# A change to a kernel

A Trainium2 kernel in raw Bass. Each change is traced through the code before it is run; then its result is given, and at the end why.

## The inputs

From the reference program:

~~~python
kernel_name = 'mk_xattn_ffn_d1_seqx_r8_09ea27'
~~~

The reference program's inputs, by name, type and shape:

~~~text
x: float32 [16, 64, 256]
ctx_2048: float32 [16, 64, 256]
L0_xattn_w: float32 [256]
L0_xattn_u: float32 [256]
L0_ffn_gate_w: float32 [256, 32]
L0_ffn_w_gate: float32 [32, 256, 96]
L0_ffn_w_up: float32 [32, 256, 96]
L0_ffn_w_down: float32 [32, 96, 256]
~~~

## The kernel

This version passes the check below. Parts that the changes do not touch are left out, as marked.

~~~python
from contextlib import ExitStack
import concourse.bass as bass
from concourse import mybir
F32 = mybir.dt.float32
F32R = mybir.dt.float32r
BF16 = mybir.dt.bfloat16
ALU = mybir.AluOpType
ACT = mybir.ActivationFunctionType
AX = mybir.AxisListType
P = 128
TOP = 8
EPS = 1e-5
LIMIT = 60.0
SEED = 2.0 ** -56
class Chain:
    def __init__(self, engine, sem):
        self.engine, self.sem, self.count, self.turn = engine, sem, 0, None
    def add(self, instruction):
        self.count += 1
        instruction.then_inc(self.sem, 1)
        return self.count if self.turn is None else self.turn * self.per_turn + self.count
    def wait(self, value):
        self.engine.wait_ge(self.sem, value)
    def link(self, instruction):
        self.wait(self.add(instruction))
    def enter(self, turn, per_turn):
        self.turn, self.per_turn, self.entered = turn, per_turn, self.count
    def leave(self, turns):
        assert self.count - self.entered == self.per_turn, (self.count - self.entered, self.per_turn)
        self.count += (turns - 1) * self.per_turn
        self.turn = None
class Unit:
    def __init__(self, n, tile, tiles, slot, norms, capped):
        self.n, self.tile, self.tiles, self.slot = n, tile, tiles, slot
        self.first_norm, self.second_norm = norms or (None, None)
        self.capped = capped
def program(nc, x, ctx_in, decay, bonus, gate_w, w_gate, w_up, w_down, out):
    NB, S, C = x.shape
    E, _, INTER = w_gate.shape
    T = NB * S
    TILES = T // P
    HALF = T // 2
    HT = TILES // 2
    KT = C // P
    BPT = P // S
    NT = 2
    SP1 = S + 1
    CAP = 2 * (T * TOP // E)
    FT = E * INTER // P
    EG = 4
    GT = EG * INTER // P
    GF = EG * INTER
    GROUPS = E // EG
    assert GT * P == GF and CAP >= HALF and KT == 2 and GROUPS % 2 == 0
    PART = KT * GF
# ... lines 56 to 62 left out
    with ExitStack() as stack:
        def sb(name, shape, dt=F32):
            return stack.enter_context(nc.sbuf_tensor(name, shape, dt))
        def sem(name):
            return stack.enter_context(nc.semaphore(name))
# ... lines 68 to 74 left out
        table_in, table_out = sb("table_in", [P, 1]), sb("table_out", [P, 1])
        neg_half = sb("neg_half", [P, HT])
        decay_sb = sb("decay_sb", [P, KT])
        bonus_sb = sb("bonus_sb", [P, KT])
# ... lines 79 to 85 left out
        gate_lo = sb("gate_lo", [P, KT, E], F32R)
        x_sb = sb("x_sb", [P, TILES, C])
        ctx_sb = sb("ctx_sb", [P, HT, C])
        ctx_tile = sb("ctx_tile", [P, 1, C])
        x1 = sb("x1", [P, TILES, C])
        h_hi = sb("h_hi", [P, KT, T], F32R)
        h_lo = sb("h_lo", [P, KT, T], F32R)
        route = sb("route", [3 * E, T], BF16)
        counts = sb("counts", [P, E])
        def sets(name, shape, dt=F32):
            return [sb(f"{name}{i}", shape(n), dt) for i, n in enumerate((NT, NT, 1))]
        PAIRS = BPT * KT
        stats, mv = sets("stats", lambda n: [P, n, 6]), sets("mv", lambda n: [P, n, 2])
        var, rstd = sets("var", lambda n: [P, n]), sets("rstd", lambda n: [P, n])
        normed = sets("normed", lambda n: [P, n, C])
        keys, values = (sets(name, lambda n: [P, n * PAIRS, SP1]) for name in ("keys", "values"))
        state = sets("state", lambda n: [P, 2, n * PAIRS, SP1])
        num, den = (sets(name, lambda n: [P, n * PAIRS, S]) for name in ("num", "den"))
        inv = [sb(f"inv{i}", [P, NT * PAIRS, S]) for i in range(2)]
        mixed = sets("mixed", lambda n: [P, KT * n * P])
        def route_sets(name, shape, dt=F32):
            return [sb(f"{name}{i}", shape(n), dt) for i, n in enumerate((HT, 1))]
        expd, replaced, rank, wts, rest = (
            route_sets(name, lambda n: [P, n, E]) for name in ("expd", "replaced", "rank", "wts", "rest"))
        top, neg_max = route_sets("top", lambda n: [P, n, TOP]), route_sets("neg_max", lambda n: [P, n])
        top_sum = route_sets("top_sum", lambda n: [P, 2, n])
        mask = route_sets("mask", lambda n: [P, n, E], BF16)
        parts = route_sets("parts", lambda n: [P, n, 3 * E], BF16)
        tile_hi = sb("tile_hi", [P, KT, P], F32R)
        tile_lo = sb("tile_lo", [P, KT, P], F32R)
# ... lines 116 to 124 left out
        bank = [stack.enter_context(nc.psum_tensor(f"bank{i}", [P, 512], F32)) for i in range(8)]
# ... lines 126 to 134 left out
        x_landed = [sem(f"x_landed{i}") for i in range(3)]
# ... lines 136 to 139 left out
        pool_chain, dve_chain, act_chain = sem("pool_chain"), sem("dve_chain"), sem("act_chain")
# ... lines 141 to 144 left out
        var_ready, rstd_ready = sem("var_ready"), sem("rstd_ready")
        k_normed, k_turned, v_turned = sem("k_normed"), sem("k_turned"), sem("v_turned")
        keys_ready, den_ready, inv_ready = sem("keys_ready"), sem("den_ready"), sem("inv_ready")
        mixed_ready, mixed_turned = sem("mixed_ready"), sem("mixed_turned")
        h_normed, h_turned, h_hi_ready, h_lo_ready = sem("h_normed"), sem("h_turned"), sem("h_hi_ready"), sem("h_lo_ready")
# ... lines 150 to 157 left out
        first_units = [Unit(n, NT * n, NT, n, (n, n + 3), False) for n in range(2)]
        LATER = HT
        def later(n):
            return Unit(n, n + 2, 1, 2, (n * 2, n * 2 + 1), True)
        early = Unit(2, HT, 1, 2, (2, 5), True)
        first_routed = Unit(0, 0, HT, 0, None, False)
        early_routed = Unit(1, HT, 1, 1, None, True)
        def later_routed(n):
            return Unit(n - 1, n + 2, 1, 1, None, True)
        ROUTED = 1 + LATER
        TURNS = GROUPS // 2
        STEPS = GROUPS * GT
        TURN_STEPS = 2 * GT
        def raw_parts(slot, part):
            r = raw[slot][:, part, :]
            if part < 2:
                return r.rearrange("p (e k i) -> p k e i", e=EG, k=KT)
            return r
        def split_view(w, slot, part):
            v = w[slot][:, part, :]
            if part < 2:
                return v.rearrange("p (k e i) -> p k e i", e=EG, k=KT)
            return v
        def up_weight(w, slot, part, k, j):
            at = k * GF + j * P
            return w[slot][:, part, at:at + P]
        def down_weight(w, slot, j, m):
            return w[slot][:, 2, j * C:(j + 1) * C].rearrange("p (c k) -> p k c", k=KT)[:, m, :]
        block = stack.enter_context(nc.Block())
        @block.sync
        def _(sp):
            sp.dma_start(x_sb[:, 0:1, :], xt[:, 0:1, :]).then_inc(x_landed[0], 16)
            sp.dma_start(x_sb[:, NT:2 * NT, :], xt[:, NT:2 * NT, :]).then_inc(x_landed[1], 16)
            sp.dma_start(ctx_sb[:, NT:2 * NT, :], ct[:, NT:2 * NT, :]).then_inc(ctx_landed[1], 16)
            sp.dma_start(x_sb[:, HT:, :], xt[:, HT:, :]).then_inc(x_landed[2], 16)
            def load(slot, group):
                experts = bass.ds(group * EG, EG)
                for part, w in ((0, wg_dram), (1, wu_dram)):
                    sp.dma_start(raw[slot][:, part, :].rearrange("p (e n) -> p e n", e=EG),
                                 w[:, experts, :]).then_inc(raw_landed[slot], 16)
                sp.dma_start(raw[slot][:, 2, :].rearrange("p (n c) -> p n c", n=GT),
                             wd_dram[:, bass.ds(group * GT, GT), :]).then_inc(raw_landed[slot], 16)
            sp.dma_start(ctx_tile[:], ct[:, HT:HT + 1, :]).then_inc(tile_landed, 16)
            load(0, 0)
            load(1, 1)
            def load_context(n):
                sp.wait_ge(v_turned, n)
                sp.dma_start(ctx_tile[:], ct[:, bass.ds(n + 2, 1), :]).then_inc(tile_landed, 16)
            def reload(half, slot, it, group):
                done = it * 6 + (half * GROUPS + slot + 1) * 3
                sp.wait_ge(w_hi_ready, done)
                sp.wait_ge(w_lo_ready, done)
                load(slot, group)
# ... lines 211 to 219 left out
            for quarter in range(4):
                sp.wait_ge(out_ready, quarter + 1)
                tiles = slice(quarter * NT, (quarter + 1) * NT)
                sp.dma_start(ot[:, tiles, :], x1[:, tiles, :]).then_inc(out_stored, 16)
            sp.wait_ge(out_stored, 64)
        @block.gpsimd
        def _(pool):
            pool.sem_inc(t_lo_ready, 1)
            chain = Chain(pool, pool_chain)
            pool.memset(ident[:], 0.0)
            pool.memset(ident_bf[:], 0.0)
            pool.memset(expert3[:], 0.0)
            pool.memset(zeros_bf[:], 0.0)
            pool.memset(ones_bf[:], 1.0)
            chain.link(pool.memset(earlier[:], 1.0))
            pool.affine_select(out=ident[:], in_=ident[:], compare_op=ALU.not_equal, fill=1.0, base=0,
                               pattern=[[-1, P]], channel_multiplier=1).then_inc(consts_ready, 1)
            pool.affine_select(out=ident_bf[:], in_=ident_bf[:], compare_op=ALU.not_equal, fill=1.0, base=0,
                               pattern=[[-1, P]], channel_multiplier=1)
            pool.affine_select(out=earlier[:], in_=earlier[:], compare_op=ALU.is_gt, fill=0.0, base=0,
                               pattern=[[1, P]], channel_multiplier=-1)
            for part in range(3):
                chain.link(pool.affine_select(out=expert3[:], in_=expert3[:], compare_op=ALU.not_equal, fill=1.0,
                                              base=-part * E, pattern=[[-1, E]], channel_multiplier=1))
            pool.memset(neg_half[:], -0.5).then_inc(consts_ready, 1)
            def split_low(slot, part, group):
                pool.wait_ge(w_hi_ready, group * 3 + part + 1)
                if not isinstance(group, int) or group >= 2:
                    pool.wait_ge(down_done, (group - 1) * GT + 2)
                pool.tensor_tensor(split_view(wlo, slot, part), raw_parts(slot, part),
                                   split_view(whi, slot, part).bitcast(F32), ALU.subtract).then_inc(w_lo_ready, 1)
            pool.wait_ge(consts_ready, 2)
            def power(u, norm):
                pool.wait_ge(var_ready, norm + 1)
                pool.tensor_tensor(rstd[u.slot][:], var[u.slot][:], neg_half[:, 0:u.tiles], ALU.pow).then_inc(rstd_ready, 1)
            def keep_low(u):
                pool.wait_ge(h_lo_ready, u.n + 1)
                pool.tensor_copy(h_lo[:, :, bass.ds(u.tile * P, P)], tile_lo[:].bitcast(F32)).then_inc(h_lo_kept, 1)
            for u in (*first_units, early):
                power(u, u.first_norm)
            for part in range(3):
                split_low(0, part, 0)
            for u in first_units:
                power(u, u.second_norm)
            power(early, early.second_norm)
            def product_low(n, k):
                pool.wait_ge(t_hi_ready, n + 2)
                pool.wait_ge(down_done, n + 1)
                pool.tensor_tensor(t_lo[k % 2][:], t_sb[:], t_hi[k % 2][:].bitcast(F32), ALU.subtract).then_inc(t_lo_ready, 1)
            def turn(half, it, front, back, final=False):
                for k in range(TURN_STEPS):
                    if not final or k < TURN_STEPS - 1:
                        product_low(it * TURN_STEPS + (half * STEPS + k), k)
                    if front and k == 0:
                        power(front, front.first_norm)
                    if front and k == 5:
                        power(front, front.second_norm)
                    ahead = k // GT + 1
                    if ahead == 1 or not final:
                        split_low(ahead % 2, k % GT, it * 2 + (half * GROUPS + ahead))
                    if back and k == 0:
                        keep_low(back)
            with pool.Fori(0, TURNS - 1) as it:
                turn(0, it, later(it + 3), later(it + 2))
            turn(0, TURNS - 1, None, later(TURNS + 1))
            with pool.Fori(0, TURNS - 1) as it:
                turn(1, it, None, None)
            turn(1, TURNS - 1, None, None, final=True)
        @block.scalar
        def _(act):
            act.dma_start(x_sb[:, 1:NT, :], xt[:, 1:NT, :]).then_inc(x_landed[0], 16)
            act.dma_start(decay_sb[:], decay.rearrange("(p k) -> p k", k=KT)).then_inc(small_landed, 16)
            act.dma_start(bonus_sb[:], bonus.rearrange("(p k) -> p k", k=KT)).then_inc(small_landed, 16)
            act.dma_start(ctx_sb[:, 0:NT, :], ct[:, 0:NT, :]).then_inc(ctx_landed[0], 16)
            act.dma_start(gate_sb[:], gate_w.rearrange("(p k) e -> p k e", k=KT)).then_inc(gate_landed, 16)
            act.sem_inc(t_hi_ready, 1)
            act.sem_inc(silu_fetched, 1)
            chain = Chain(act, act_chain)
            def decay_factors():
                act.wait_ge(small_landed, 32)
                act.wait_ge(zeroed, 1)
                for n, table in zip((NT, 1), factors):
                    for k in range(KT):
                        rows = table[:, k * n * BPT:(k + 1) * n * BPT, 1:]
                        nc.scalar.activation(rows, rows, ACT.Exp, bias=decay_sb[:, k:k + 1]).then_inc(factors_ready, 1)
                act.wait_ge(shift_ready, 1)
                nc.scalar.activation(gain[:], near[:], ACT.Exp).then_inc(factors_ready, 1)
            def exps(u):
                act.wait_ge(k_turned if u.slot < 2 else v_turned, u.n + 1)
                per, cols = u.tiles * BPT, u.tiles * P
                for k in range(KT):
                    fr = k_ps[u.slot][:, k * cols:(k + 1) * cols].rearrange("p (b s) -> p b s", s=S)
                    last = nc.scalar.activation(keys[u.slot][:, k * per:(k + 1) * per, 1:], fr, ACT.Exp,
                                                bias=shift[:, k:k + 1])
                last.then_inc(keys_ready, 1)
            def invert():
                for u in first_units:
                    act.wait_ge(den_ready, u.n + 1)
                    chain.link(nc.scalar.activation(inv[u.slot][:], den[u.slot][:], ACT.Ln))
                    nc.scalar.activation(inv[u.slot][:], inv[u.slot][:], ACT.Exp, scale=-1.0).then_inc(inv_ready, 1)
            def spread_experts():
                act.wait_ge(consts_ready, 2)
                nc.scalar.activation(spread[:], expert3[:, :, None].to_broadcast([3 * E, E, INTER]), ACT.Copy).then_inc(tables_ready, 1)
            def take_h(u):
                act.wait_ge(h_turned, u.n + 1)
                cols = u.tiles * P
                fr = h_ps[u.slot][:, 0:KT * cols].rearrange("p (k t) -> p k t", k=KT)
                if u.slot < 2:
                    at = u.tile * P
                    nc.scalar.activation(h_hi[:, :, at:at + cols], fr, ACT.Copy).then_inc(h_hi_ready, 1)
                else:
                    nc.scalar.activation(tile_hi[:], fr, ACT.Copy).then_inc(h_hi_ready, 1)
                    act.wait_ge(h_hi_ready, u.n + 1)
                    nc.scalar.activation(h_hi[:, :, bass.ds(u.tile * P, P)], tile_hi[:].bitcast(F32), ACT.Copy)
            def route_exps(u):
                act.wait_ge(max_ready, u.n + 1)
                for t in range(u.tiles):
                    last = nc.scalar.activation(expd[u.slot][:, t, :], logits_ps[u.slot][:, t * E:(t + 1) * E], ACT.Exp,
                                                bias=neg_max[u.slot][:, t:t + 1])
                last.then_inc(expd_ready, 1)
            def take_route(u):
                act.wait_ge(parts_turned, u.n + 1)
                cols = u.tiles * P
                fr = parts_ps[u.slot][0:3 * E, 0:cols]
                nc.scalar.activation(route[:, bass.ds(u.tile * P, cols)], fr, ACT.Copy).then_inc(route_ready, 1)
            def fetch_silu(n):
                act.wait_ge(silu_fetched, n + 1)
                nc.scalar.activation(table_out[:], table_in[:], ACT.Silu).then_inc(silu_fetched, 1)
            def split_high(slot, part, group):
                act.wait_ge(raw_landed[slot], group * 24 + (48 - slot * 24))
                if not isinstance(group, int) or group >= 2:
                    act.wait_ge(down_done, (group - 1) * GT + 2)
                nc.scalar.activation(split_view(whi, slot, part), raw_parts(slot, part), ACT.Copy).then_inc(w_hi_ready, 1)
            nc.scalar.preload_act_table_set("natural_log_exp_and_others")
            decay_factors()
            for u in first_units:
                exps(u)
            act.wait_ge(gate_landed, 16)
            nc.scalar.activation(gate_hi[:], gate_sb[:], ACT.Copy).then_inc(gate_hi_ready, 1)
            for part in range(3):
                split_high(0, part, 0)
            exps(early)
            invert()
            spread_experts()
            for u in first_units:
                take_h(u)
            route_exps(first_routed)
            def step(n, k, between=None):
                act.wait_ge(g_ready, n + 1)
                act.wait_ge(t1_ready, n + 1)
                nc.scalar.activation(s_sb[:], g_ps[k % 2][:], ACT.Silu).then_inc(s_ready, 1)
                if between:
                    between()
                act.wait_ge(t_ready, n + 2)
                act.wait_ge(down_done, n + 1)
                nc.scalar.activation(t_hi[k % 2][:], t_sb[:], ACT.Copy).then_inc(t_hi_ready, 1)
            def turn(half, it, front, back, routed, first_turn=False, final=False):
                def all_exps():
                    if back:
                        route_exps(routed)
                    if front:
                        exps(front)
                    fetch_silu(it * 2)
                beside = {2: all_exps}
                if first_turn:
                    beside[0] = lambda: take_route(first_routed)
                    beside[1] = lambda: take_h(back)
                if half == 0 and not first_turn:
                    fetch_silu(it * 2 - 1)
                for k in range(TURN_STEPS):
                    step(it * TURN_STEPS + (half * STEPS + k), k, beside.get(k) if half == 0 else None)
                    if back and k == 0 and not first_turn:
                        take_h(back)
                    ahead = k // GT + 1
                    if ahead == 1 or not final:
                        split_high(ahead % 2, k % GT, it * 2 + (half * GROUPS + ahead))
                    if back and k == TURN_STEPS - 1:
                        take_route(routed)
            def take_y(half):
                act.wait_ge(down_done, (half + 1) * STEPS + 2)
                if half:
                    act.wait_ge(y_turned, 2)
                for q in range(2):
                    cols = slice(q * NT * P, (q + 1) * NT * P)
                    nc.scalar.activation(y_sb[:, 0, cols], y_ps[0][:, cols], ACT.Copy).then_inc(y_copied[0], 1)
            turn(0, 0, later(3), later(2), later_routed(2), first_turn=True)
            with act.Fori(1, TURNS - 1) as it:
                turn(0, it, later(it + 3), later(it + 2), later_routed(it + 2))
            turn(0, TURNS - 1, None, later(TURNS + 1), later_routed(TURNS + 1))
            take_y(0)
            with act.Fori(0, TURNS - 1) as it:
                turn(1, it, None, None, None)
            turn(1, TURNS - 1, None, None, None, final=True)
            take_y(1)
        @block.tensor
        def _(pe):
            def turn_kv(u):
                if u is first_units[0]:
                    pe.wait_ge(consts_ready, 1)
                pe.wait_ge(k_normed, u.n + 1)
                if u.slot < 2:
                    context = ctx_sb[:, u.tile:u.tile + u.tiles, :]
                else:
                    pe.wait_ge(tile_landed, (u.n - 1) * 16)
                    if u is not early:
                        pe.wait_ge(h_normed, u.n)
                    context = ctx_tile[:]
                for to, src, turned in ((k_ps[u.slot], normed[u.slot][:], k_turned), (v_ps[u.slot], context, v_turned)):
                    if turned is v_turned and u.slot < 2:
                        pe.wait_ge(ctx_landed[u.slot], 16)
# ... lines 430 to 435 left out
            def turn_mixed(u):
                pe.wait_ge(mixed_ready, u.n + 1)
                for t in range(u.tiles):
                    for k in range(KT):
                        at = (t * KT + k) * P
                        last = nc.tensor.transpose(mixed_ps[u.slot][:, at:at + P],
                                                   mixed[u.slot][:, (k * u.tiles + t) * P:(k * u.tiles + t + 1) * P], ident[:])
                last.then_inc(mixed_turned, 1)
            def turn_h(u):
                pe.wait_ge(h_normed, u.n + 1)
                if u.slot == 2:
                    pe.wait_ge(route_ready, u.n - 1)
                for t in range(u.tiles):
                    rows = normed[u.slot][:, t, :].rearrange("p (c k) -> p k c", k=KT)
                    for k in range(KT):
                        at = (k * u.tiles + t) * P
                        last = nc.tensor.transpose(h_ps[u.slot][:, at:at + P], rows[:, k, :], ident[:])
                last.then_inc(h_turned, 1)
            def logits(u):
                if u is first_routed:
                    pe.wait_ge(gate_ready, 1)
                for t in range(u.tiles):
                    if t % NT == 0:
                        pe.wait_ge(h_hi_ready, u.n + (t // NT + 1 if u is first_routed else 2))
                        pe.wait_ge(h_lo_ready, u.n + (t // NT + 1 if u is first_routed else 2))
                    if u is first_routed:
                        cols = slice((u.tile + t) * P, (u.tile + t + 1) * P)
# ... lines 463 to 484 left out
            def turn_parts(u):
                pe.wait_ge(parts_ready, u.n + 1)
                to = parts_ps[u.slot]
                for t in range(u.tiles):
                    last = nc.tensor.transpose(to[0:3 * E, t * P:(t + 1) * P], parts[u.slot][:, t, :], ident_bf[:])
                last.then_inc(parts_turned, 1)
            def project(n, half, part, slot, j, odd, group):
# ... lines 492 to 501 left out
                for i, (w, h, k) in enumerate(terms):
                    last = nc.tensor.matmul(ps[:], up_weight(w, slot, part, k, j), h[:, k, tokens],
                                            start=(i == 0), stop=(i == len(terms) - 1))
                last.then_inc(ready, 1)
            def weights(n, half, tile):
                pe.wait_ge(t1_ready, n + 1)
                nc.tensor.matmul(w_ps[:], spread[:].rearrange("p e i -> p (e i)")[:, bass.ds(tile * P, P)],
                                 route[:, half * HALF:(half + 1) * HALF], start=True, stop=True).then_inc(w_turned, 1)
# ... lines 510 to 522 left out
            def keep_clock(count):
                for i in range(count):
                    nc.tensor.matmul(bank[7][:], zeros_bf[:, 0:P], zeros_bf[:], start=(i == 0), stop=(i == count - 1))
            def start_sums():
                for m in range(KT):
                    nc.tensor.matmul(y_ps[m][:], zeros_bf[:, 0:P], zeros_bf[:], start=True, stop=False)
            def turn_output(half):
                if half:
                    pe.wait_ge(out_ready, 2)
                for q in range(2):
                    for k in range(KT):
                        pe.wait_ge(y_copied[k], half * 2 + q + 1)
                    for t in range(NT):
                        for k in range(KT):
                            at, token = (t * KT + k) * P, (q * NT + t) * P
                            last = nc.tensor.transpose(out_ps[q][:, at:at + P], y_sb[:, k, token:token + P], ident[:])
                    last.then_inc(y_turned, 1)
            def turn(half, it, front, back, routed, first_turn=False, last_turn=False):
                for k in range(TURN_STEPS):
                    n = it * TURN_STEPS + (half * STEPS + k)
                    slot, j = k // GT, k % GT
                    final = half == 1 and last_turn and k == TURN_STEPS - 1
                    if final:
                        weights(n, half, it * TURN_STEPS + k)
                    if half or not first_turn or k:
                        project(n, half, 1, slot, j, k % 2, it * 2 + (half * GROUPS + slot))
                    if back and first_turn and k == 1:
                        project(n + 1, half, 0, 0, 2, 0, 0)
                        turn_h(back)
                    if first_turn and k == 0:
                        pe.wait_ge(route_ready, ROUTED if half else 1)
                        if half == 0:
                            pe.wait_ge(tables_ready, 1)
                    if not final:
                        weights(n, half, it * TURN_STEPS + k)
                    if front and k == 1:
                        turn_kv(front)
                    if back and k == 1:
                        logits(routed)
                    if back and k == 3:
                        ranks(routed)
                    if front and k == 5:
                        turn_mixed(front)
                    if back and k == 5:
                        turn_parts(routed)
                    if half == 0 and first_turn and k == 0:
                        keep_clock(5)
                    elif half == 0 and first_turn and k == 1:
                        pass
                    elif k < TURN_STEPS - 1 or not last_turn:
                        project(n + 1, half, 0, (k + 1) // GT % 2, (k + 1) % GT, (k + 1) % 2,
                                it * 2 + (half * GROUPS + (k + 1) // GT))
                    elif half == 0:
                        pe.wait_ge(h_lo_kept, LATER)
                        project(n + 1, 1, 0, 0, 0, 0, GROUPS)
                    if k > 0:
                        down(n - 1, (k - 1) // GT, (k - 1) % GT, (k - 1) % 2, it * 2 + (half * GROUPS + (k - 1) // GT))
                    elif not first_turn:
                        down(n - 1, 1, GT - 1, 1, None)
                    else:
                        if half:
                            turn_output(0)
                        start_sums()
                    if back and k == 0 and not first_turn:
                        turn_h(back)
# ... lines 588 to 613 left out
            with pe.Fori(1, TURNS - 1) as it:
                turn(1, it, None, None, None)
            turn(1, TURNS - 1, None, None, None, last_turn=True)
            down(2 * STEPS - 1, 1, GT - 1, 1, None, last_step=True)
            turn_output(1)
        @block.vector
        def _(dve):
            dve.sem_inc(t1_ready, 1)
            dve.sem_inc(t_ready, 1)
            chain = Chain(dve, dve_chain)
            link = chain.link
            for table in factors:
                last = nc.vector.memset(table[:], 0.0)
# ... lines 627 to 629 left out
            nc.vector.memset(counts[:], 0.0)
            link(nc.vector.memset(table_in[:], 0.0))
            def settle():
                dve.sem_inc(settled, 1)
            def link_settled(instruction):
                chain.link(instruction)
                settle()
            def norm_stats(src, *units):
                for u in units:
                    for t in range(u.tiles):
                        last = nc.vector.bn_stats(stats[u.slot][:, t, :], src[:, u.tile + t, :])
                link_settled(last)
                for u in units:
                    for t in range(u.tiles):
                        last = nc.vector.bn_aggr(mv[u.slot][:, t, :], stats[u.slot][:, t, :])
                link(last)
                for u in units:
                    nc.vector.tensor_scalar(var[u.slot][:], mv[u.slot][:, :, 1], EPS, None, ALU.add).then_inc(var_ready, 1)
            def norm_apply(u, src, ready, norm):
                dve.wait_ge(rstd_ready, norm + 1)
                for t in range(u.tiles):
                    last = nc.vector.tensor_scalar(normed[u.slot][:, t, :], src[:, u.tile + t, :], mv[u.slot][:, t, 0:1],
                                                   rstd[u.slot][:, t:t + 1], ALU.subtract, ALU.mult)
                last.then_inc(ready, 1)
            def stats_x(u):
                dve.wait_ge(x_landed[u.slot], 32 if u.slot == 0 else 16)
                norm_stats(x_sb, u)
            def norm_x(u):
                norm_apply(u, x_sb, k_normed, u.first_norm)
            def bonus_parts():
                dve.wait_ge(small_landed, 32)
                nc.vector.tensor_scalar(near[:], bonus_sb[:], LIMIT, -LIMIT, ALU.min, ALU.max)
                link(nc.vector.tensor_scalar(shrink[:], bonus_sb[:], -1.0, 0.0, ALU.mult, ALU.min))
                nc.vector.tensor_scalar(shift[:], shrink[:], -LIMIT, None, ALU.max).then_inc(shift_ready, 1)
            def flat(a):
                return a.rearrange("p b s -> p (b s)")
            def recur(u):
                s, per = u.slot, u.tiles * BPT
                by_decay = flat(factors[0 if s < 2 else 1][:])
                dve.wait_ge(keys_ready, u.n + 1)
                dve.wait_ge(v_turned, u.n + 1)
                v = v_ps[s][:, 0:KT * u.tiles * P].rearrange("p (b s) -> p b s", s=S)
                nc.vector.tensor_scalar(values[s][:, :, 0:1], v[:, :, 0:1], SEED, None, ALU.mult)
                weighed = chain.add(nc.vector.tensor_tensor(values[s][:, :, 1:], keys[s][:, :, 1:], v, ALU.mult))
                dve.wait_ge(factors_ready, 2 * KT + 1)
                q_done = chain.add(nc.vector.tensor_tensor_scan(flat(state[s][:, 1]), by_decay, flat(keys[s][:]), 0.0, ALU.mult, ALU.add))
                chain.wait(weighed)
                p_done = chain.add(nc.vector.tensor_tensor_scan(flat(state[s][:, 0]), by_decay, flat(values[s][:]), 0.0, ALU.mult, ALU.add))
                for to, now, before, done in ((den, keys, state[s][:, 1], q_done), (num, values, state[s][:, 0], p_done)):
                    chain.wait(done)
                    for k in range(KT):
                        rows = slice(k * per, (k + 1) * per)
                        last = nc.vector.scalar_tensor_tensor(out=to[s][:, rows, :], in0=now[s][:, rows, 1:], scalar=gain[:, k:k + 1],
                                                              in1=before[:, rows, 0:S], op0=ALU.mult, op1=ALU.add)
                    if to is den and s < 2:
                        last.then_inc(den_ready, 1)
                    else:
                        done = chain.add(last)
                return done
            def invert(u, done):
                chain.wait(done)
                link(nc.vector.reciprocal(den[u.slot][:], den[u.slot][:]))
            def recur_and_invert(u):
                invert(u, recur(u))
            def mix(u):
                s = u.slot
                if s < 2:
                    y = keys[s][:, :, 1:]
                    dve.wait_ge(inv_ready, u.n + 1)
                    link(nc.vector.tensor_tensor(y, den[s][:], inv[s][:], ALU.mult))
                    link(nc.vector.scalar_tensor_tensor(out=den[s][:], in0=y, scalar=2.0, in1=inv[s][:],
                                                        op0=ALU.subtract, op1=ALU.mult))
                nc.vector.tensor_tensor(mixed[s][:].rearrange("p (b s) -> p b s", s=S), num[s][:], den[s][:],
                                        ALU.mult).then_inc(mixed_ready, 1)
            def add_mixed(*units):
                for u in units:
                    dve.wait_ge(mixed_turned, u.n + 1)
                    for t in range(u.tiles):
                        y = mixed_ps[u.slot][:, t * C:(t + 1) * C].rearrange("p (k c) -> p c k", k=KT)
                        last = nc.vector.tensor_tensor(x1[:, u.tile + t, :].rearrange("p (c k) -> p c k", k=KT),
                                                       x_sb[:, u.tile + t, :].rearrange("p (c k) -> p c k", k=KT), y,
                                                       ALU.subtract if u.slot < 2 else ALU.add)
                link_settled(last)
                norm_stats(x1, *units)
            def norm_h(u):
                norm_apply(u, x1, h_normed, u.second_norm)
            def h_low(u):
                dve.wait_ge(h_hi_ready, u.n + 1)
                cols = slice(u.tile * P, (u.tile + u.tiles) * P) if u.slot < 2 else None
                fr = h_ps[u.slot][:, 0:KT * u.tiles * P].rearrange("p (k t) -> p k t", k=KT)
                hi, lo = (h_hi[:, :, cols], h_lo[:, :, cols]) if u.slot < 2 else (tile_hi[:], tile_lo[:])
                nc.vector.tensor_tensor(lo, fr, hi.bitcast(F32), ALU.subtract).then_inc(h_lo_ready, 1)
            def largest(u):
                dve.wait_ge(logits_ready, u.n + 1)
                n = slice(0, u.tiles)
                lg = logits_ps[u.slot][:, 0:u.tiles * E].rearrange("p (n e) -> p n e", e=E)
                nc.vector.tensor_reduce(neg_max[u.slot][:, n], lg, AX.X, ALU.max, negate=True).then_inc(max_ready, 1)
            def choose(u):
# ... lines 728 to 733 left out
                for t in range(u.tiles):
                    nc.vector.match_replace(out=replaced[u.slot][:, t, :], in_to_replace=top[u.slot][:, t, :],
                                            in_values=expd[u.slot][:, t, :], imm_value=-1.0)
                link(nc.vector.reduce_sum(top_sum[u.slot][:, 0, n], top[u.slot][:, n, :], AX.X))
                nc.vector.reciprocal(top_sum[u.slot][:, 1, n], top_sum[u.slot][:, 0, n])
                nc.vector.tensor_scalar(mask[u.slot][:, n, :], replaced[u.slot][:, n, :], 0.0, None, ALU.is_lt).then_inc(mask_ready, 1)
                dve.wait_ge(mask_ready, u.n + 1)
                for t in range(u.tiles):
                    last = nc.vector.scalar_tensor_tensor(out=wts[u.slot][:, t, :], in0=expd[u.slot][:, t, :],
                                                          scalar=top_sum[u.slot][:, 1, t:t + 1], in1=mask[u.slot][:, t, :],
                                                          op0=ALU.mult, op1=ALU.mult)
                link(last)
            def weigh(u):
                s, n = u.slot, slice(0, u.tiles)
                def count():
                    dve.wait_ge(ranks_ready, u.n + 1)
                    link(nc.vector.tensor_tensor(counts[:], counts[:], ranks_ps[s][:, u.tiles * E:(u.tiles + 1) * E], ALU.add))
                if u.capped:
                    dve.wait_ge(ranks_ready, u.n + 1)
                    for t in range(u.tiles):
                        last = nc.vector.tensor_tensor(rank[s][:, t, :], ranks_ps[s][:, t * E:(t + 1) * E], counts[:], ALU.add)
                    link(last)
                    link(nc.vector.scalar_tensor_tensor(out=wts[s][:, n, :], in0=rank[s][:, n, :], scalar=float(CAP),
                                                        in1=wts[s][:, n, :], op0=ALU.is_lt, op1=ALU.mult))
                    count()
                part = [parts[s][:, n, i * E:(i + 1) * E] for i in range(3)]
                first = chain.add(nc.vector.tensor_copy(part[0], wts[s][:, n, :]))
                if not u.capped:
                    count()
                chain.wait(first)
                link(nc.vector.tensor_tensor(rest[s][:, n, :], wts[s][:, n, :], part[0], ALU.subtract))
                link(nc.vector.tensor_copy(part[1], rest[s][:, n, :]))
                nc.vector.tensor_tensor(part[2], rest[s][:, n, :], part[1], ALU.subtract).then_inc(parts_ready, 1)
            for u in first_units:
                stats_x(u)
            bonus_parts()
            for u in first_units:
                norm_x(u)
            stats_x(early)
            recur(first_units[0])
            norm_x(early)
            recur(first_units[1])
            for u in first_units:
                mix(u)
            add_mixed(*first_units)
            in_hand = recur(early)
            for u in first_units:
                norm_h(u)
            dve.wait_ge(gate_hi_ready, 1)
            nc.vector.tensor_tensor(gate_lo[:], gate_sb[:], gate_hi[:].bitcast(F32), ALU.subtract).then_inc(gate_ready, 1)
            invert(early, in_hand)
            for u in first_units:
                h_low(u)
            mix(early)
            largest(first_routed)
            choose(first_routed)
            weigh(first_routed)
            def step(n, k):
                dve.wait_ge(w_turned, n + 1)
                dve.wait_ge(s_ready, n + 1)
                dve.wait_ge(t_ready, n + 1)
                nc.vector.tensor_tensor(t1_sb[:], w_ps[:], s_sb[:], ALU.mult).then_inc(t1_ready, 1)
                dve.wait_ge(t1_ready, n + 2)
                dve.wait_ge(u_ready, n + 1)
                dve.wait_ge(t_hi_ready, n + 1)
                dve.wait_ge(t_lo_ready, n + 1)
                nc.vector.tensor_tensor(t_sb[:], u_ps[:], t1_sb[:], ALU.mult).then_inc(t_ready, 1)
            def turn(half, it, front, back, routed, first_turn=False):
                beside = {0: [(stats_x, front), (h_low, back), (norm_x, front)],
                          1: [(largest, routed)], 2: [(choose, routed)], 3: [(recur_and_invert, front)],
                          4: [(mix, front), (weigh, routed)], 5: [(add_mixed, front), (norm_h, front)]}
                if first_turn:
                    beside[0] = [(add_mixed, early), (norm_h, early)] + beside[0]
                for k in range(TURN_STEPS):
                    step(it * TURN_STEPS + (half * STEPS + k), k)
                    for stage, u in beside.get(k, []):
                        if u:
                            stage(u)
            LINKS = 20
            def take_y(half):
                dve.wait_ge(down_done, (half + 1) * STEPS + 2)
                if half:
                    dve.wait_ge(y_turned, 2)
                for q in range(2):
                    cols = slice(q * NT * P, (q + 1) * NT * P)
                    nc.vector.tensor_copy(y_sb[:, 1, cols], y_ps[1][:, cols]).then_inc(y_copied[1], 1)
            def add_output(half):
                for q in range(2):
                    dve.wait_ge(y_turned, half * 2 + q + 1)
                    for t in range(NT):
                        y = out_ps[q][:, t * C:(t + 1) * C].rearrange("p (k c) -> p c k", k=KT)
                        rows = x1[:, half * HT + q * NT + t, :].rearrange("p (c k) -> p c k", k=KT)
                        last = nc.vector.tensor_tensor(rows, rows, y, ALU.add)
                    last.then_inc(out_ready, 1)
            turn(0, 0, later(3), later(2), later_routed(2), first_turn=True)
            with dve.Fori(0, TURNS - 2) as again:
                chain.enter(again, LINKS)
                turn(0, again + 1, later(again + 4), later(again + 3), later_routed(again + 3))
            chain.leave(TURNS - 2)
            turn(0, TURNS - 1, None, later(TURNS + 1), later_routed(TURNS + 1))
            take_y(0)
            turn(1, 0, None, None, None)
# ... lines 836 to 840 left out
            dve.wait_ge(down_done, 2 * STEPS)
            nc.vector.tensor_tensor(t_lo[1][:], t_sb[:], t_hi[1][:].bitcast(F32), ALU.subtract).then_inc(t_lo_ready, 1)
            take_y(1)
            add_output(1)
_INS = ['x', 'ctx_2048', 'L0_xattn_w', 'L0_xattn_u', 'L0_ffn_gate_w', 'L0_ffn_w_gate', 'L0_ffn_w_up', 'L0_ffn_w_down']
_OUTS = [((16, 64, 256), 'float32')]
def kernel(**inputs):
# ... lines 848 to 853 left out
    for name in _INS:
        a = _np.ascontiguousarray(inputs[name])
        arrays[f"in_{name}_dram"] = a
        args.append(nc.dram_tensor(f"in_{name}_dram", a.shape, _mybir.dt.from_np(a.dtype), kind="ExternalInput").ap())
    for i, (shape, dtype) in enumerate(_OUTS):
        dt = _mybir.dt.from_np(_np.dtype(dtype))
        args.append(nc.dram_tensor(f"out_{i}_dram", shape, dt, kind="ExternalOutput").ap())
# ... lines 861 to 865 left out
~~~

## The check

Each version is built for the chip and then run in the instruction-level simulator with its race detector on. The run must end, and the outputs must be finite and agree with the reference within bounds. A version can fail by a data race, a semaphore race, a deadlock, NaN or inf, wrong values, a read of memory that it has not written, or a refusal by the build. The simulator fills memory that was never written with NaN and refuses most reads of bytes that still belong to an earlier tile.

## Change 1, to the kernel above

~~~diff
--- before.py
+++ after.py
@@ -97,6 +97,7 @@
         PAIRS = BPT * KT
         stats, mv = sets("stats", lambda n: [P, n, 6]), sets("mv", lambda n: [P, n, 2])
         var, rstd = sets("var", lambda n: [P, n]), sets("rstd", lambda n: [P, n])
+        neg_mean, offset = sets("neg_mean", lambda n: [P, n]), sets("offset", lambda n: [P, n])
         normed = sets("normed", lambda n: [P, n, C])
         keys, values = (sets(name, lambda n: [P, n * PAIRS, SP1]) for name in ("keys", "values"))
         state = sets("state", lambda n: [P, 2, n * PAIRS, SP1])
@@ -251,7 +252,13 @@
             pool.wait_ge(consts_ready, 2)
             def power(u, norm):
                 pool.wait_ge(var_ready, norm + 1)
-                pool.tensor_tensor(rstd[u.slot][:], var[u.slot][:], neg_half[:, 0:u.tiles], ALU.pow).then_inc(rstd_ready, 1)
+                if u.slot == 2 and u is not early:
+                    if norm is u.first_norm:
+                        pool.wait_ge(h_normed, u.n)
+                    else:
+                        pool.wait_ge(k_normed, u.n + 1)
+                chain.link(pool.tensor_tensor(rstd[u.slot][:], var[u.slot][:], neg_half[:, 0:u.tiles], ALU.pow))
+                pool.tensor_tensor(offset[u.slot][:], neg_mean[u.slot][:], rstd[u.slot][:], ALU.mult).then_inc(rstd_ready, 1)
             def keep_low(u):
                 pool.wait_ge(h_lo_ready, u.n + 1)
                 pool.tensor_copy(h_lo[:, :, bass.ds(u.tile * P, P)], tile_lo[:].bitcast(F32)).then_inc(h_lo_kept, 1)
@@ -312,6 +319,18 @@
                     last = nc.scalar.activation(keys[u.slot][:, k * per:(k + 1) * per, 1:], fr, ACT.Exp,
                                                 bias=shift[:, k:k + 1])
                 last.then_inc(keys_ready, 1)
+            def norm_apply(u, src, ready, norm):
+                act.wait_ge(rstd_ready, norm + 1)
+                for t in range(u.tiles):
+                    tile = u.tile + t
+                    last = nc.scalar.activation(normed[u.slot][:, t, :], src[:, bass.ds(tile, 1), :] if u.slot == 2 else src[:, tile, :],
+                                                ACT.Identity, bias=offset[u.slot][:, t:t + 1], scale=rstd[u.slot][:, t:t + 1])
+                last.then_inc(ready, 1)
+            def norm_x(u):
+                act.wait_ge(x_landed[u.slot], 32 if u.slot == 0 else 16)
+                norm_apply(u, x_sb, k_normed, u.first_norm)
+            def norm_h(u):
+                norm_apply(u, x1, h_normed, u.second_norm)
             def invert():
                 for u in first_units:
                     act.wait_ge(den_ready, u.n + 1)
@@ -353,7 +372,10 @@
             nc.scalar.preload_act_table_set("natural_log_exp_and_others")
             decay_factors()
             for u in first_units:
+                norm_x(u)
+            for u in first_units:
                 exps(u)
+            norm_x(early)
             act.wait_ge(gate_landed, 16)
             nc.scalar.activation(gate_hi[:], gate_sb[:], ACT.Copy).then_inc(gate_hi_ready, 1)
             for part in range(3):
@@ -361,6 +383,8 @@
             exps(early)
             invert()
             spread_experts()
+            for u in first_units:
+                norm_h(u)
             for u in first_units:
                 take_h(u)
             route_exps(first_routed)
@@ -382,7 +406,7 @@
                     fetch_silu(it * 2)
                 beside = {2: all_exps}
                 if first_turn:
-                    beside[0] = lambda: take_route(first_routed)
+                    beside[0] = lambda: (take_route(first_routed), norm_h(early))
                     beside[1] = lambda: take_h(back)
                 if half == 0 and not first_turn:
                     fetch_silu(it * 2 - 1)
@@ -393,6 +417,10 @@
                     ahead = k // GT + 1
                     if ahead == 1 or not final:
                         split_high(ahead % 2, k % GT, it * 2 + (half * GROUPS + ahead))
+                    if front and k == (1 if first_turn else 0):
+                        norm_x(front)
+                    if front and k == TURN_STEPS - 1:
+                        norm_h(front)
                     if back and k == TURN_STEPS - 1:
                         take_route(routed)
             def take_y(half):
@@ -644,18 +672,13 @@
                         last = nc.vector.bn_aggr(mv[u.slot][:, t, :], stats[u.slot][:, t, :])
                 link(last)
                 for u in units:
+                    if src is x_sb and u.slot == 2 and u is not early:
+                        dve.wait_ge(rstd_ready, u.first_norm)
+                    nc.vector.tensor_scalar(neg_mean[u.slot][:], mv[u.slot][:, :, 0], -1.0, None, ALU.mult)
                     nc.vector.tensor_scalar(var[u.slot][:], mv[u.slot][:, :, 1], EPS, None, ALU.add).then_inc(var_ready, 1)
-            def norm_apply(u, src, ready, norm):
-                dve.wait_ge(rstd_ready, norm + 1)
-                for t in range(u.tiles):
-                    last = nc.vector.tensor_scalar(normed[u.slot][:, t, :], src[:, u.tile + t, :], mv[u.slot][:, t, 0:1],
-                                                   rstd[u.slot][:, t:t + 1], ALU.subtract, ALU.mult)
-                last.then_inc(ready, 1)
             def stats_x(u):
                 dve.wait_ge(x_landed[u.slot], 32 if u.slot == 0 else 16)
                 norm_stats(x_sb, u)
-            def norm_x(u):
-                norm_apply(u, x_sb, k_normed, u.first_norm)
             def bonus_parts():
                 dve.wait_ge(small_landed, 32)
                 nc.vector.tensor_scalar(near[:], bonus_sb[:], LIMIT, -LIMIT, ALU.min, ALU.max)
@@ -711,8 +734,6 @@
                                                        ALU.subtract if u.slot < 2 else ALU.add)
                 link_settled(last)
                 norm_stats(x1, *units)
-            def norm_h(u):
-                norm_apply(u, x1, h_normed, u.second_norm)
             def h_low(u):
                 dve.wait_ge(h_hi_ready, u.n + 1)
                 cols = slice(u.tile * P, (u.tile + u.tiles) * P) if u.slot < 2 else None
@@ -767,18 +788,13 @@
             for u in first_units:
                 stats_x(u)
             bonus_parts()
-            for u in first_units:
-                norm_x(u)
             stats_x(early)
             recur(first_units[0])
-            norm_x(early)
             recur(first_units[1])
             for u in first_units:
                 mix(u)
             add_mixed(*first_units)
             in_hand = recur(early)
-            for u in first_units:
-                norm_h(u)
             dve.wait_ge(gate_hi_ready, 1)
             nc.vector.tensor_tensor(gate_lo[:], gate_sb[:], gate_hi[:].bitcast(F32), ALU.subtract).then_inc(gate_ready, 1)
             invert(early, in_hand)
@@ -799,11 +815,11 @@
                 dve.wait_ge(t_lo_ready, n + 1)
                 nc.vector.tensor_tensor(t_sb[:], u_ps[:], t1_sb[:], ALU.mult).then_inc(t_ready, 1)
             def turn(half, it, front, back, routed, first_turn=False):
-                beside = {0: [(stats_x, front), (h_low, back), (norm_x, front)],
+                beside = {0: [(stats_x, front), (h_low, back)],
                           1: [(largest, routed)], 2: [(choose, routed)], 3: [(recur_and_invert, front)],
-                          4: [(mix, front), (weigh, routed)], 5: [(add_mixed, front), (norm_h, front)]}
+                          4: [(mix, front), (weigh, routed)], 5: [(add_mixed, front)]}
                 if first_turn:
-                    beside[0] = [(add_mixed, early), (norm_h, early)] + beside[0]
+                    beside[0] = [(add_mixed, early)] + beside[0]
                 for k in range(TURN_STEPS):
                     step(it * TURN_STEPS + (half * STEPS + k), k)
                     for stage, u in beside.get(k, []):
~~~

### Trace

1. The hunks, in order.
- Allocations: `neg_mean` and `offset`, three sets each of [P, n] F32.
- Pool `power`: new waits on `h_normed` or `k_normed` for later units. The `pow` into `rstd` is now linked on `pool_chain`. A multiply into `offset` now carries the `rstd_ready` increment.
- ScalarE: `norm_apply`, `norm_x` and `norm_h` added. They write `normed[slot]`, read `x_sb` or `x1`, and increment `k_normed` or `h_normed`.
- ScalarE prologue: calls for the first units and `early`.
- ScalarE turn: `norm_h(early)` in `beside[0]`, `norm_x(front)` at k = 1 or 0, and `norm_h(front)` at k = 5.
- VectorE `norm_stats`: `neg_mean` write and a wait on `rstd_ready`.
- VectorE: `norm_apply`, `norm_x`, `norm_h` and their calls removed.

2. Sizes. x is (16, 64, 256), so T = 1024, TILES = 8, HT = 4, BPT = 2. Stages run to k = 5 as the last step, so TURN_STEPS = 6 and GT = 3. Fronts must cover tiles 5, 6 and 7, which are later(3), later(4) and later(5). That gives TURNS = 4. Norm numbers are 0/3, 1/4, early 2/5, then 6/7, 8/9, 10/11. The new buffers add 2·(2+2+1)·4 = 40 bytes per partition, which is small growth.

3. New operands. `pool.tensor_tensor(offset..., neg_mean..., rstd..., ALU.mult)` is all SBUF F32, legal for Pool. The ACTIVATE computes func(scale·in + bias) and takes [P,1] pointers, as the Trainium skill's ScalarE page states. Identity is a filler function in every set there. The value is x·rstd − mean·rstd, the same mathematics as before. For slot 2 the input is `src[:, bass.ds(tile, 1), :]`, [P,1,C], against an output of [P,C]. Both hold 256 elements per partition; whether the builder demands equal ranks is not printed, so a small build risk remains.

4. Who writes `neg_mean` before Pool reads it? VectorE writes it before the `var` instruction that increments `var_ready`, and Pool waits `var_ready >= norm + 1`. VectorE is strict FIFO, so the first reads are covered. Can VectorE overwrite it too early? later(3) waits `rstd_ready >= 6`, which is the early unit's norm 5 finished. later(4) waits 8, which is norm 7 finished. For second norms, `add_mixed` waits `mixed_turned`, which lies behind `keys_ready`, `v_turned`, `k_normed` and so `rstd_ready`. Ordered.

5. Can Pool overwrite `rstd[2]` or `offset[2]` while ScalarE reads them? `norm is u.first_norm` compares the same attribute object, so it holds for expressions too. later(3), first norm: `h_normed >= 3`, the early unit's `norm_h` done. Second norm: `k_normed >= 4`, its own `norm_x` done. later(4) gets 4 and 5. These cover the cross-engine reuse.

6. `normed[2]` reuse. In the first turn `take_h(back)` waits `h_turned >= 3` in step 1's `between`, before `norm_x(front)` at k = 1. In later turns `take_h(back)` precedes `norm_x(front)` at k = 0. `norm_h(front)` follows `exps(front)`, which waits `v_turned`. The transposes that read `normed` have finished in each case.

7. Is there a cycle in the first turn? ScalarE step 0 does Silu, `take_route`, then `norm_h(early)` on `rstd_ready >= 6`. That needs VectorE `add_mixed(early)`, after VectorE step 0, which needs `s_ready` 1 and `w_turned` 1. Both come before `norm_h(early)` blocks: Silu is issued first, and `route_ready` is given by `take_route`. TensorE `turn_h(early)` at k = 1 then gets `h_normed` 3. `turn_kv(later(3))` waits `k_normed >= 4`. ScalarE reaches it after step 1, which needs `t_ready` 3. VectorE step 1 needs `w_turned` 2 and `u_ready` 2, both issued before `turn_kv`. ScalarE step 1 also needs `down_done >= 2`; the first real `down` comes after `turn_kv`. The totals STEPS + 2 in `take_y` imply two starting increments; their line is left out, so this closes on that count only.

8. Later turns. Turn 1, k = 0: ScalarE runs step 6, `take_h`, and `split_high` with group 3, which waits 2·3+2 = 8, reached by `down(5)`. Then `norm_x` waits `rstd_ready >= 9`. Pool's `power` needs `var_ready` 9 from `stats_x` and `h_normed` 4 from turn 0's `norm_h(front)`. No cycle appears. At k = 5 Pool's second `power` waits for `add_mixed`, which follows VectorE step 5, so ScalarE's `norm_h` gets its value.

9. The VectorE chain. `LINKS = 20` counts links inside the loop turn. The removed `norm_apply` had none, and the new `neg_mean` line has none, so `leave` still sees 20.

10. The Pool chain. `chain.link` increments `pool_chain` and waits for the value `add` returns. With `turn` None that is the plain `self.count`. Before the change all Pool links stood in straight-line code: one on `earlier` and three on `expert3`, count 4. The prologue now calls `power` six times, links 5 to 10, each executed once. These are sound.

11. Does the link work inside `with pool.Fori(0, TURNS - 1) as it`? The body is traced once and there is no `chain.enter` on Pool. So the first `power` has the fixed wait 11 and the second the fixed wait 12.
- Trip it = 0: `pow` raises 10 to 11, wait 11; then 11 to 12, wait 12. Correct.
- Trip it = 1: the semaphore is already 12. The `pow` for later(4) will make it 13, but the wait is `>= 11`, already met. The second `pow` will make it 14 and waits `>= 12`, also met.
- Trip it = 2: the values are 15 and 16 against waits of 11 and 12.
From the second trip nothing orders the write of `rstd[2]` before `offset`'s read of it.

12. Could Pool's queue order close this? The Trainium skill's GPSIMD page says completion of an instruction does not hold back the next Pool instruction; a core starts the next as it finishes its own share. Here each core reads only its own partitions, so the hardware hazard may be mild. The kernel nevertheless guards such pairs: `chain.link` between the `expert3` selects, and `act.wait_ge(h_hi_ready, u.n + 1)` before ScalarE reads its own `tile_hi`. VectorE's loop carries `chain.enter(again, LINKS)` so that its same-engine waits move with the trip. A race detector that needs a completion wait sees an uncovered read after write. The only instruction between the two on Pool is the stale wait.

13. Is it rather a semaphore race? `pool_chain` is incremented by Pool alone, in order, and never cleared. The stale threshold is certainly met; what is left unordered is the memory access to `rstd[2]`.

14. Weighing. The cross-engine waits, the values and the link count on VectorE hold as far as printed. The certain defect is the fixed Pool wait in the loop, met at it = 1 for later(4). The unit dimension in the activation input is a weaker build risk. The forecast is a data race on `rstd[2]` between Pool's `pow` and Pool's multiply.

Verdict before the run: it fails with a data race (chance of passing: 9 in 100).

### Result

The version failed with a data race.

~~~text
RaceCondition: Single-core race (core 0)
READ(rstd2) without proper synchronization with prior op WRITE(rstd2) which is Pool instruction #52, but this READ is only synchronized with Pool instructions through #49.
Prior Instruction I-281 :  PL TensorTensor wait:S[h_normed]>=R[Pool_tmp_273] out=[dt.float32@rstd2_set:[[1, 128], [1, 1]]] in=[dt.float32@var2_set:[[1, 128], [1, 1]], dt.float32@neg_half_set:[[4, 128], [1, 1]]] op=AluOpType.pow  update:S[pool_chain]++1
Current Instruction I-283 :  PL TensorTensor wait:S[pool_chain]>=11 out=[dt.float32@offset2_set:[[1, 128], [1, 1]]] in=[dt.float32@neg_mean2_set:[[1, 128], [1, 1]], dt.float32@rstd2_set:[[1, 128], [1, 1]]] op=AluOpType.mult  update:S[rstd_ready]++1
~~~

## Trying a fix

Step 11 found it. WRITE(rstd2), Pool instruction #52, is the `pow` I-281; the READ is multiply I-283, whose fixed `pool_chain` wait of 11 fits only trip 0. Synchronization reaches only #49. `chain.enter` and `leave` must advance both loop thresholds, 11 and 12, by two per trip.

~~~diff
--- before.py
+++ after.py
@@ -288,5 +288,7 @@
                         keep_low(back)
             with pool.Fori(0, TURNS - 1) as it:
+                chain.enter(it, 2)
                 turn(0, it, later(it + 3), later(it + 2))
+            chain.leave(TURNS - 1)
             turn(0, TURNS - 1, None, later(TURNS + 1))
             with pool.Fori(0, TURNS - 1) as it:
~~~

The waits become 2·it + 11 and 2·it + 12, so each multiply waits for its own trip's `pow`. The two links satisfy the assertion in `leave`, and no buffer grows. One risk remains: from the second trip, `norm_x(front)` on ScalarE no longer follows VectorE's `h_low(back)`, which could expose sharing in left-out PSUM placements. That is less likely than a pass. Chance of passing: 84 in 100.

The patched version passed the check.

The run confirms that the race is gone and that no deadlock or wrong value lay behind it; the patched version was not run on a chip. The patch cures the fault: both waits now move with the trip. It gives up no part of the change. The forecast's PSUM risk was a guess at left-out lines. No other printed Pool loop holds a link.

## Why change 1 failed

The deciding rule is the race message's: a read needs proper synchronization with the prior write, which for two Pool instructions means a wait or an explicit drain that covers that write. The values come from the code: with `turn` None, `add` returns a plain Python count, which stays constant in a loop body.

Before the change, `pow` carried the `rstd_ready` increment itself and Pool did not read `rstd` back. The reader was VectorE, whose wait moved with `norm`.

Harm on a chip is unclear. Both operations cover the same partitions, and the Trainium skill's GPSIMD page warns of stale reads of what a different core wrote.

The trace in hindsight. Step 11 decided it. Step 10 rightly cleared the six prologue links, each run once, and step 9 the VectorE count.

Step 7 leaned on a left-out line for the two starting `down_done` increments, and step 3 left open the rank of `src[:, bass.ds(tile, 1), :]`. The patched version keeps both places as they were, so the build accepts that operand and no deadlock follows there. Step 12 called the chip hazard possibly "mild"; no run settles that.

To carry over. When a change puts a wait for an increment made on each trip into a body that a hardware loop repeats, check on the second trip that the awaited value moves with the loop index, unless the semaphore is cleared between trips, and, where a later wait uses the count, that the count is advanced after the loop.
